# A change to a kernel

A Trainium2 kernel in raw Bass. Each change is traced through the code before it is run; then its result is given, and at the end why.

## The inputs

From the reference program:

~~~python
kernel_name = 'mk_macaron_d2_jaxref_r8_3e36d1'
~~~

The reference program's inputs, by name, type and shape:

~~~text
L0_attn_x: float32 [8, 256, 128]
L0_attn_Wqkv: float32 [384, 128]
L0_attn_Wout: float32 [128, 128]
L0_attn_bout: float32 [128]
L0_ffn_gate_w: float32 [128, 8]
L0_ffn_w1: float32 [8, 128, 512]
L0_ffn_w2: float32 [8, 512, 128]
L1_attn_W_q: float32 [128, 128]
L1_attn_b_q: float32 [128]
L1_attn_W_k: float32 [128, 128]
L1_attn_b_k: float32 [128]
L1_attn_W_v: float32 [128, 128]
L1_attn_b_v: float32 [128]
L1_attn_W_o: float32 [128, 128]
L1_attn_b_o: float32 [128]
L1_attn_rel_k_table: float32 [5, 8]
L1_attn_rel_v_table: float32 [5, 8]
L1_ffn_gate_W: float32 [8, 128]
L1_ffn_w1_e: float32 [8, 128, 512]
L1_ffn_w3_e: float32 [8, 128, 512]
L1_ffn_w2_e: float32 [8, 512, 128]
L1_ffn_w1_s: float32 [8, 128, 64]
L1_ffn_w3_s: float32 [8, 128, 64]
L1_ffn_w2_s: float32 [8, 64, 128]
~~~

## The kernel

This version passes the check below. Parts that the changes do not touch are left out, as marked.

~~~python
from contextlib import ExitStack
import numpy as np
import concourse.bass as bass
from concourse import mybir
FP32 = mybir.dt.float32
BF16 = mybir.dt.bfloat16
FP32R = mybir.dt.float32r
I32 = mybir.dt.int32
U32 = mybir.dt.uint32
ALU = mybir.AluOpType
ACT = mybir.ActivationFunctionType
AX = mybir.AxisListType
P = 128
B, S, D = 8, 256, 128
TPB = S // P
T = B * TPB
# ... lines 17 to 21 left out
GROUP = 4
# ... lines 23 to 25 left out
FETCHED = 12
SLOTS = 16
# ... lines 28 to 66 left out
        self.left = self.sb("probs_left", [P, T, E])
# ... lines 68 to 77 left out
        views, at = {}, 0
# ... lines 79 to 98 left out
        self.sem, self.base = net.shared(name)
        net.counts[name] = self.base + 16 * many
    def at(self, n):
        return self.base + 16 * n
class Chain:
    def __init__(self, eng, sem, base=0):
        self.eng, self.sem, self.base, self.n = eng, sem, base, 0
# ... lines 106 to 109 left out
    def then_wait(self, ins):
        self.eng.wait_ge(self.sem, self(ins))
class Tally:
    def __init__(self, net, name, per, turns=B):
        self.sem, self.base = net.shared(name)
        self.new = self.base == 0
        self.per = per
        net.counts[name] = self.base + turns * per
    def prime(self, eng):
        if self.new:
            eng.sem_inc(self.sem, 1)
    def at(self, n, k):
        return n * self.per + (self.base + k + 1)
class Spread:
    def __init__(self, net, name):
        self.net = net
# ... lines 126 to 131 left out
    def vector(self, dve, g):
        net, v = self.net, self.net.nc.vector
        tiles = range(g * GROUP, (g + 1) * GROUP)
# ... lines 135 to 144 left out
        at = slice(g * GROUP, (g + 1) * GROUP)
        v.tensor_scalar_add(net.vareps[:, at], net.mv[:, at, 1], EPS).then_inc(self.var_ready, 1)
    def gpsimd(self, pool, groups=range(T // GROUP)):
        net = self.net
        for g in groups:
            pool.wait_ge(self.var_ready, self.var_at + g + 1)
            at = slice(g * GROUP, (g + 1) * GROUP)
            net.nc.gpsimd.tensor_tensor(net.rstd[:, at], net.vareps[:, at], net.minus_half[:, at],
                                        ALU.pow).then_inc(self.rstd_ready, 1)
    def wait(self, dve, g):
        dve.wait_ge(self.rstd_ready, self.rstd_at + g + 1)
class Front:
    def __init__(self, net, name, gate_w, normed, early):
        self.net, self.gate_w, self.normed, self.early = net, gate_w, normed, early
        groups = T // GROUP - early
        self.spread = Spread(net, name)
# ... lines 161 to 184 left out
    def early_rows(self, pool, g):
        self.spread.gpsimd(pool, range(g, g + 1))
        self.spread.wait(pool, g)
# ... lines 188 to 191 left out
        net = self.net
# ... lines 193 to 199 left out
        net, nc = self.net, self.net.nc
# ... lines 201 to 204 left out
        net, at = self.net, self.columns(g)
# ... lines 206 to 214 left out
        net = self.net
        return net.nc.tensor.matmul(net.bank[7][:, t * E:(t + 1) * E], net.xnT[:, t * P:(t + 1) * P], self.gate_w,
                                    start=True, stop=True)
    def vector(self, dve, chain, unit):
        net, v = self.net, self.net.nc.vector
# ... lines 220 to 228 left out
        for g in range(first, groups):
            if g + 1 < groups:
                self.spread.vector(dve, g + 1)
            self.spread.wait(dve, g)
# ... lines 233 to 251 left out
        net, nc = self.net, self.net.nc
# ... lines 253 to 258 left out
        net = self.net
# ... lines 260 to 262 left out
        net = self.net
# ... lines 264 to 283 left out
    at = slice(t, t + 1)
    return ops.tensor_scalar(dst, net.x[:, at, :].rearrange("p a d -> p (a d)"), net.mv[:, at, 0],
                                       net.rstd[:, at], ALU.subtract, ALU.mult)
class ExpertChoice:
    def __init__(self, net, name, gate_w, w1, w2, loaded, weights=None, attention=None):
        self.net, self.gate_w, self.w1, self.w2, self.weights = net, gate_w, w1, w2, weights
        self.before = net.ready
# ... lines 291 to 303 left out
        self.turned = Tally(net, "choice_turned", 1, HALVES)
# ... lines 305 to 313 left out
        self.spread = Tally(net, "choice_spread", E // 2, pairs)
# ... lines 315 to 321 left out
        net.ready = (self.added.sem, self.added.at(pairs, 0))
# ... lines 323 to 338 left out
    def largest_logits(self, dve, h):
        net, v, at = self.net, self.net.nc.vector, self.tiles_of(h)
# ... lines 341 to 344 left out
        v.tensor_tensor(net.logit[:, at, :], lg, net.rmax[:, at].unsqueeze(2).to_broadcast([P, HALF, E]),
                        ALU.subtract).then_inc(self.logit.sem, 1)
    def probabilities(self, dve, h):
        net, v, at, chain = self.net, self.net.nc.vector, self.tiles_of(h), self.chains[h]
# ... lines 349 to 351 left out
        chain.then_wait(v.tensor_tensor(net.prob[:, at, :], net.prob[:, at, :],
                                        net.rsum[:, at].unsqueeze(2).to_broadcast([P, HALF, E]), ALU.mult))
# ... lines 354 to 356 left out
        net, v = self.net, self.net.nc.vector
# ... lines 358 to 360 left out
        net, v, chain = self.net, self.net.nc.vector, self.chains[h]
# ... lines 362 to 365 left out
    def positions(self, dve, h):
        net, v, chain = self.net, self.net.nc.vector, self.chains[h]
        chain(v.scalar_tensor_tensor(net.gateT[:, :], net.leftT[:, :], 0.0, net.probT[:, :], ALU.is_lt, ALU.mult))
# ... lines 369 to 371 left out
        chain.then_wait(v.tensor_tensor(net.posT[:, :], net.probT[:, :], net.leftT[:, :], ALU.mult))
        v.tensor_copy(net.posTb[h], net.posT[:, :]).then_inc(self.picked.sem, 1)
        assert chain.n == self.router_steps.per, chain.n
    def gates_and_positions(self, dve, h):
        net, v, at = self.net, self.net.nc.vector, self.tiles_of(h)
        dve.wait_ge(self.turned.sem, self.turned.at(h, 1))
# ... lines 378 to 382 left out
    def prime_vector(self, dve):
        for t in (self.xn, self.logit, self.router_steps, self.picked, self.routed, self.prepared,
                  self.spread, self.summed, self.added):
            t.prime(dve)
    def vector(self, dve):
        net, v = self.net, self.net.nc.vector
# ... lines 389 to 403 left out
        def prepare_tile(i, q):
# ... lines 405 to 408 left out
            v.tensor_tensor(net.pick[:, q, :, :], pos.unsqueeze(2).to_broadcast([P, E, CAP]),
                            net.numbers[:, :].unsqueeze(1).to_broadcast([P, E, CAP]), ALU.is_equal
# ... lines 411 to 415 left out
        def spread(i, e):
# ... lines 417 to 419 left out
            v.tensor_scalar(net.back[:, both, :], net.bank[6].rearrange("p (a k) -> p a k", a=2),
                            net.number_col[:, :], None, ALU.is_equal).then_inc(self.spread.sem, 1)
        def add(i, e):
# ... lines 423 to 425 left out
            for q in range(4):
                t = i * 4 + q
                at = slice(t, t + 1) if isinstance(t, int) else bass.ds(t, 1)
                z = net.bank[4 + q // 2][:, (q % 2) * D:(q % 2 + 1) * D]
                if e == 0:
                    ins = v.tensor_scalar(net.acc[:, q, :], z, net.gate[:, at, e], None, ALU.mult)
                else:
                    ins = v.scalar_tensor_tensor(net.acc[:, q, :], z, net.gate[:, at, e], net.acc[:, q, :],
                                                 ALU.mult, ALU.add)
# ... lines 435 to 455 left out
        def experts(i, more):
            for e in range(E + 2):
                if e < E and e % 2 == 0:
                    spread(i, e)
# ... lines 460 to 479 left out
            at = slice(i * 4, i * 4 + 4) if isinstance(i, int) else bass.ds(i * 4, 4)
            v.scalar_tensor_tensor(net.x[:, at, :], net.accb[:, :, :], 0.5, net.x[:, at, :], ALU.mult,
# ... lines 482 to 484 left out
        net, g = self.net, self.net.nc.gpsimd
# ... lines 486 to 497 left out
    def gpsimd(self, pool):
        self.split_rows(pool, 0)
        self.group_front(pool, 1, 0)
        self.group_front(pool, 1, 1)
        self.split_rows(pool, 1)
# ... lines 503 to 521 left out
        at = self.tiles_of(h)
# ... lines 523 to 525 left out
    def prime_scalar(self, act):
        for t in (self.xnT, self.exps, self.xgT, self.hidden, self.ycopied):
            t.prime(act)
    def scalar(self, act):
        net, nc = self.net, self.net.nc
# ... lines 531 to 572 left out
        net = self.net
# ... lines 574 to 581 left out
        net = self.net
# ... lines 583 to 589 left out
        net = self.net
        pe.wait_ge(self.router_steps.sem, self.router_steps.at(h, 5))
        pr = net.gate[:, self.tiles_of(h), :].rearrange("p t e -> p (t e)")
        for tt in range(TPB):
# ... lines 594 to 596 left out
    def turn_choice(self, pe, h):
        net = self.net
# ... lines 599 to 603 left out
        ins.then_inc(self.turned.sem, 1)
    def prime_tensor(self, pe):
        for t in (self.xnT_psum, self.logits, self.probT_psum, self.turned, self.gathered, self.bcast,
                  self.up, self.down, self.combined):
            t.prime(pe)
    def tensor(self, pe):
        net, nc, mm = self.net, self.net.nc, self.net.nc.tensor.matmul
# ... lines 611 to 620 left out
        def gather(i):
            pe.wait_ge(self.spread.sem, self.spread.at(i, 0))
# ... lines 623 to 633 left out
        def broadcast(i, e):
# ... lines 635 to 639 left out
            pe.wait_ge(self.spread.sem, self.spread.at(i, e // 2))
# ... lines 641 to 657 left out
        def combine(i, e):
            pe.wait_ge(self.ycopied.sem, self.ycopied.at(i, e + 1))
            pe.wait_ge(self.spread.sem, self.spread.at(i, e // 2 + 1))
# ... lines 661 to 692 left out
def choice_buffers(net):
# ... lines 694 to 697 left out
    net.shared_upper = net.late_rounded[:, net.choice_at + CHOICE_WORDS - 2 * F:]
    net.rowsels = v["row_selectors"].rearrange("r (i m) -> r i m", i=2)
    net.posTb = [v["pick_number_T_bf16"][:, h * S:(h + 1) * S] for h in range(HALVES)]
    net.posT = v["pick_number_T"]
    front = net.kv2[:, :, :, :, :].rearrange("p a b c d -> p (a b c d)"), net.xnT
    net.half_normed = [f[:, 0:HALF * D].rearrange("p (t d) -> p t d", t=HALF) for f in front]
    net.half_xnT = [f[:, HALF * D:2 * HALF * D] for f in front]
    net.probT, net.leftT, net.gateT = v["prob_T"], v["left_T"], v["gate_T"]
    net.pos = v["pick_number"].rearrange("p (t e) -> p t e", e=E)
    net.y = v["pick_results"].rearrange("p (a d) -> p a d", a=2)
    net.xnq = net.prod2[:, :, :, :].rearrange("p a b d -> p (a b) d")
    net.pick = net.xnT_upper.rearrange("p (q e k) -> p q e k", q=4, e=E)
    parts = net.xnT_lower[:, 0:2 * 4 * D].rearrange("p (i q d) -> p i q d", i=2, q=4)
    net.xnq_upper, net.xnq_lower = parts[:, 0], parts[:, 1]
    third = net.choice_at // 3
    net.back = net.late[:, third:2 * third].rearrange("p (a k) -> p a k", a=4)
    net.xgT = net.late[:, 2 * third:3 * third].rearrange("p (e b k) -> p e b k", e=E, b=2)
    net.numbers = net.sb("numbers_row", [P, CAP])
    net.number_col = net.sb("numbers_column", [P, 1])
    net.choice_steps = net.sem("choice_constants_steps")
    net.choice_const = net.sem("choice_constants_ready")
# ... lines 719 to 731 left out
        ins = g.affine_select(out=part, in_=part, compare_op=ALU.is_equal, fill=0.0, base=-2 * E * i,
                              pattern=[[-1, E], [-E, 2], [0, CAP]], channel_multiplier=1)
# ... lines 734 to 738 left out
    at = T * D
    net.normed_rows = v["normed"].rearrange("p (t d) -> p t d", t=T)
    net.back_rows = net.late[:, 0:T * TOP * D].rearrange("p (t k d) -> p t k d", t=T, k=TOP)
    after = T * D + 2 * 2 * P
    net.block_rows = net.late[:, after:after + FETCHED * D].rearrange("p (s d) -> p s d", s=FETCHED)
    net.block_T = net.late_rounded[:, at:at + 4 * P].rearrange("p (i s k) -> p i s k", i=2, s=2)
    net.at_row = v["at_row"].rearrange("p (s k) -> p s k", s=RING)
    net.in_block = v["in_block"].rearrange("p (c i b) -> p c i b", c=T * TOP, i=2)
    net.which_block = net.xnT[:, 0:T * TOP * BLOCKS].rearrange("p (c b) -> p c b", c=T * TOP)
    net.results = net.xnT[:, 0:SLOTS * D].rearrange("p (s d) -> p s d", s=SLOTS)
    net.hidden = net.hid[:, 0].rearrange("p (s f) k -> p s (f k)", s=2)
    net.hiddenT = net.hid[:, 1].rearrange("p (s f) k -> p s f k", s=2)
    net.place = net.sb("row_places", [P, T, TOP], U32)
    small = net.v[:, :, :, :].rearrange("p a b d -> p (a b d)")
    net.choice_gate = small[:, 0:32].rearrange("p (t k) -> p t k", k=TOP)
    net.choice_block = small[:, 32:64].rearrange("p (t k) -> p t k", k=TOP)
    net.choice_row = small[:, 64:96].rearrange("p (t k) -> p t k", k=TOP)
    net.choice_parts = small[:, 96:160].bitcast(U32).rearrange("p (i t k) -> p i t k", i=2, k=TOP)
    net.sorted = small[:, 160:160 + 2 * BLOCKS].rearrange("p (i b) -> p i b", i=2)
    net.source = small[:, 240:240 + BLOCKS].bitcast(U32)
    net.empty = small[:, 280:280 + BLOCKS]
    net.target = small[:, 320:320 + BLOCKS].bitcast(U32)
    net.chosen = net.sb("chosen_bf16", [P, T, E], BF16)
    net.blocks = net.sb("blocks_by_expert", [P, E])
    net.block_end = net.sb("block_ends", [P, E])
    net.expert_of = net.sb("expert_of_block", [1, BLOCKS], I32)
# ... lines 765 to 802 left out
class TokenChoice:
    def __init__(self, net, name, gate_w, w2, weights, expert=None):
# ... lines 805 to 829 left out
        self.turned = Tally(net, "tokens_turned", n, 1)
# ... lines 831 to 844 left out
    def sync(self, sp):
# ... lines 846 to 851 left out
        for slot, landed in enumerate(self.returned):
            sp.wait_ge(landed.sem, landed.at(len(range(slot, BLOCKS, SLOTS))))
# ... lines 854 to 858 left out
    def prime_vector(self, dve):
        for t in (self.front.xn, self.front.lower, self.front.logit, self.router_steps, self.selected, self.placed,
                  self.experts, self.gated, self.out, self.rows_lower, self.at_row, self.indexed, self.added):
            t.prime(dve)
    def vector(self, dve):
# ... lines 864 to 869 left out
        def gated(i):
            dve.wait_ge(self.act.sem, self.act.at(0, i + 1))
            dve.wait_ge(self.up.sem, self.up.at(0, 2 * i + 2))
            dve.wait_ge(self.turned.sem, self.turned.at(0, max(i - 1, 0)))
            v.tensor_tensor(net.hidden[:, i % 2, :], net.sil[:, i % 2, :], net.bank[2 + i % 2],
                            ALU.mult).then_inc(self.gated.sem, 1)
# ... lines 876 to 879 left out
        def out(i):
# ... lines 881 to 883 left out
            if kind == "shared":
                v.scalar_tensor_tensor(net.x[:, n, :], y, SHARED, net.x[:, n, :], ALU.mult,
                                       ALU.add).then_inc(self.out.sem, 1)
                return
            slot, turn = n % SLOTS, n // SLOTS
            if turn:
                dve.wait_ge(self.returned[slot].sem, self.returned[slot].at(turn))
            v.tensor_scalar(net.results[:, slot, :], y, net.sorted[:, 1, n:n + 1], None,
                            ALU.mult).then_inc(self.out.sem, 1)
# ... lines 893 to 900 left out
        def at_rows(r):
# ... lines 902 to 904 left out
            v.tensor_tensor(net.at_row[:, :, :], net.row_numbers[:, :].unsqueeze(1).to_broadcast([P, RING, P]),
                            row.unsqueeze(2).to_broadcast([P, RING, P]), ALU.is_equal).then_inc(self.at_row.sem, 1)
# ... lines 907 to 927 left out
        for g in range(groups):
# ... lines 929 to 934 left out
            if attention and g == 1:
                dve.wait_ge(*self.group_done(0))
                attention.spread.vector(dve, 0)
            if attention and g == 2:
                attention.spread.wait(dve, 0)
# ... lines 940 to 947 left out
    def token_choice(self, dve, chain, unit):
# ... lines 949 to 957 left out
        for t in range(T):
            ins = v.match_replace(net.left[:, t, :], net.top8[:, t, :], net.prob[:, t, :], TAKEN)
        chain.then_wait(ins)
        v.tensor_scalar(net.chosen[:, :, :], net.left[:, :, :], 0.0, None, ALU.is_lt).then_inc(self.selected.sem, 1)
        unit(0)
        taken = net.logit
        chain(v.tensor_scalar(taken[:, :, :], net.left[:, :, :], 0.0, None, ALU.is_lt))
        chain.then_wait(v.tensor_scalar(net.left[:, :, :], net.left[:, :, :], 0.0, 0.25, ALU.is_lt, ALU.mult))
        chain(v.tensor_tensor(net.gate[:, :, :], net.left[:, :, :], net.prob[:, :, :], ALU.mult))
# ... lines 967 to 970 left out
        chain.then_wait(v.tensor_tensor_scan(temp[1], net.resume[:, :, :].rearrange("p e t -> p (e t)"), temp[0], 0.0,
                                             ALU.mult, ALU.add))
        chain(v.tensor_tensor(by_expert[2], by_expert[1][:, :, T - 1:T].to_broadcast([P, E, T]),
                              net.block_sizes[:, :].unsqueeze(1).to_broadcast([P, E, T]), ALU.is_gt))
# ... lines 975 to 979 left out
        chain.then_wait(v.scalar_tensor_tensor(by_expert[0], net.blocks[:, :].unsqueeze(2).to_broadcast([P, E, T]),
                                               float(P), by_expert[0], ALU.mult, ALU.add))
# ... lines 982 to 984 left out
        chain.then_wait(v.tensor_tensor(by_tile[1], by_tile[1], taken[:, :, :], ALU.mult))
# ... lines 986 to 995 left out
        chain.then_wait(v.tensor_tensor(by_tile[2], by_tile[1], later[:, :].unsqueeze(2).to_broadcast([P, T, E]),
                                        ALU.is_equal))
        chain.then_wait(v.tensor_tensor(by_tile[2], by_tile[2], net.gate[:, :, :], ALU.mult))
# ... lines 999 to 1002 left out
    def in_blocks(self, dve, chain, r):
        net, v = self.net, self.net.nc.vector
        at, every = slice(r * RING, (r + 1) * RING), [P, RING, BLOCKS]
        flat = lambda c: c[:, :, :].rearrange("p t k -> p (t k)")[:, at].unsqueeze(2).to_broadcast(every)
        chain.then_wait(v.tensor_tensor(net.which_block[:, at, :], net.block_numbers[:, :].unsqueeze(1).to_broadcast(every),
                                        flat(net.choice_block), ALU.is_equal))
        v.tensor_tensor(net.in_block[:, at, 0, :], net.which_block[:, at, :], flat(net.choice_number), ALU.mult)
        v.tensor_tensor(net.in_block[:, at, 1, :], net.which_block[:, at, :], flat(net.choice_gate),
                        ALU.mult).then_inc(self.placed.sem, 1)
    def block_experts(self, dve, chain):
        net, v = self.net, self.net.nc.vector
        after = net.accb[0:1, :, :].rearrange("p a d -> p (a d)")[:, 0:BLOCKS * E].rearrange("p (n e) -> p n e", e=E)
        chain.then_wait(v.tensor_tensor(after, net.block_numbers[0:1, :].unsqueeze(2).to_broadcast([1, BLOCKS, E]),
                                        net.block_end[0:1, :].unsqueeze(1).to_broadcast([1, BLOCKS, E]), ALU.is_ge))
        number = net.acc[0:1, 0, 0:BLOCKS]
        chain.then_wait(v.reduce_sum(number, after, AX.X))
        v.tensor_scalar(net.expert_of[:, :], number, float(E - 1), float(F), ALU.min,
                        ALU.mult).then_inc(self.experts.sem, 1)
    def block_sources(self, dve, chain):
# ... lines 1022 to 1026 left out
        chain(v.tensor_scalar(net.empty[:, :], choice, 0.0, float(NOWHERE), ALU.is_equal, ALU.mult))
# ... lines 1028 to 1031 left out
    def gpsimd(self, pool):
        net, g = self.net, self.net.nc.gpsimd
        self.front.spread.gpsimd(pool, range(self.front.early, T // GROUP))
        def fetch(b):
            slot = b % FETCHED
            if b >= FETCHED:
                pool.wait_ge(self.rowsT.sem, self.rowsT.at(0, b - FETCHED + 1))
            source = bass.IndirectOffsetOnAxis(ap=net.source[:, b:b + 1], axis=0)
            g.indirect_dma_start(net.block_rows[:, slot, :], None, self.token_rows, source
                                 ).then_inc(self.fetched[slot].sem, 16)
        for landed in self.stored:
            pool.wait_ge(landed.sem, landed.at(1))
        pool.wait_ge(self.indexed.sem, self.indexed.at(0, 1))
        for b in range(FETCHED):
            fetch(b)
        for b in range(BLOCKS):
            slot = b % SLOTS
            pool.wait_ge(self.out.sem, self.out.at(0, self.first_block + b + 1))
            target = bass.IndirectOffsetOnAxis(ap=net.target[:, b:b + 1], axis=0)
            g.indirect_dma_start(self.result_rows, target, net.results[:, slot, :], None,
                                 bounds_check=T * P * TOP - 1, oob_is_err=False).then_inc(self.returned[slot].sem, 16)
            if b + FETCHED < BLOCKS:
                fetch(b + FETCHED)
    def prime_scalar(self, act):
        for t in (self.front.xnT, self.front.exps, self.act, self.hidT, self.rows_upper):
            t.prime(act)
    def scalar(self, act):
# ... lines 1059 to 1066 left out
        def hidden_T(i):
            act.wait_ge(self.turned.sem, self.turned.at(0, i + 1))
# ... lines 1069 to 1089 left out
    def prime_tensor(self, pe):
        for t in (self.front.xnT_psum, self.front.logits, self.counted, self.up, self.turned, self.down, self.rowsT,
                  self.moved):
            t.prime(pe)
    def tensor(self, pe):
# ... lines 1095 to 1136 left out
        def turn_rows(b):
            slot = b % FETCHED
            pe.wait_ge(self.fetched[slot].sem, self.fetched[slot].at(b // FETCHED + 1))
            pe.wait_ge(self.rows_lower.sem, self.rows_lower.at(0, b))
            nc.tensor.transpose(net.bank[7][:, 0:P], net.block_rows[:, slot, :],
                                net.ident[:, :]).then_inc(self.rowsT.sem, 1)
        def turn_hidden(i):
# ... lines 1144 to 1148 left out
            ins.then_inc(self.turned.sem, 1)
# ... lines 1150 to 1196 left out
class Attention:
    def __init__(self, net, name, rel, w, tokens=None):
        self.net, self.name, self.rel, self.w = net, name, rel, w
# ... lines 1200 to 1204 left out
        self.pairs = ((0, 0), (1, 0), (1, 1)) if rel else ((0, 0), (1, 1))
        self.units = [(qt, kt, u) for qt, kt in self.pairs for u in range(2)]
        nu = len(self.units)
        self.units_first = sum(1 for qt, _, _ in self.units if qt == 0)
        self.spread = Spread(net, name)
# ... lines 1210 to 1213 left out
        self.proj_read = Tally(net, "attn_proj_read", 2)
# ... lines 1215 to 1218 left out
        self.qkT = Tally(net, "attn_qkT", 4)
        self.a_scored = Tally(net, "attn_a_scored", nu)
        self.amax = Tally(net, "attn_amax", nu)
        self.mparts = Tally(net, "attn_mparts", 1)
        self.qTb = Tally(net, "attn_qTb", 2)
# ... lines 1224 to 1226 left out
        self.special = Tally(net, "attn_special", 1)
        self.pspecial = Tally(net, "attn_pspecial", 1)
        self.attended = Tally(net, "attn_attended", 2)
        self.oT_psum = Tally(net, "attn_oT_psum", 1)
        self.oT = Tally(net, "attn_oT", 1)
# ... lines 1232 to 1241 stand in the diff
    def permute(self, copy, dst, src, back=False):
        if self.rel:
            return copy(dst[:, 0:S], src[:, 0:S])
        for tt in range(TPB):
            runs = ((slice(tt * P, tt * P + 120), slice(tt * 120, tt * 120 + 120)),
# ... lines 1247 to 1254 left out
    def turns(self, eng, first, step):
        first()
        for n in range(B):
            step(n, n % 2, n + 1 < B, n + 2 < B)
# ... lines 1259 to 1267 left out
    def prime_vector(self, dve):
        for t in (self.xn, self.proj_read, self.parts, self.stacks, self.amax, self.mparts, self.special, self.attended,
                  self.added, self.vready, self.front_steps, self.max_steps, self.back_steps):
            t.prime(dve)
    def vector(self, dve):
# ... lines 1273 to 1275 left out
        if not self.begun:
            self.spread.vector(dve, 0)
            self.spread.wait(dve, 0)
        def project(n, b, tt, chain):
            dve.wait_ge(self.proj.sem, self.proj.at(n, tt + 1))
            main, shifted = self.projected(n, tt)
            if self.rel:
                chain(v.tensor_tensor(net.qk[:, tt, :], main[:, 0:2 * D], net.add_far[:, 0:2 * D], ALU.add))
                chain(v.tensor_tensor(net.v[:, b, tt, :], main[:, 2 * D:3 * D], net.add_far[:, 2 * D:3 * D], ALU.add))
                chain(v.tensor_tensor(net.kv2[:, b, tt, 0, :], main[:, D:3 * D], net.add_self[:, :], ALU.add))
                v.tensor_tensor(net.kv2[:, b, tt, 1, :], shifted[:, 0:2 * D], net.add_prev[:, :],
                                ALU.add).then_inc(self.proj_read.sem, 1)
            else:
                chain(v.tensor_copy(net.qk[:, tt, :], main[:, 0:2 * D]))
                v.tensor_copy(net.v[:, b, tt, :], main[:, 2 * D:3 * D]).then_inc(self.proj_read.sem, 1)
        def split(n, b, chain, between=lambda: None, then=lambda: None):
            dve.wait_ge(self.proj_read.sem, self.proj_read.at(n, 2))
            chain.then_wait(v.tensor_copy(net.part[:, 0], net.qk[:, :, :]))
            chain.then_wait(v.tensor_tensor(net.rest[:, :, :], net.qk[:, :, :], net.part[:, 0], ALU.subtract))
# ... lines 1295 to 1300 left out
            for tt in range(TPB):
                slots = net.qs[:, b, tt, :, 0:48].rearrange("p h (s d) -> p h s d", d=HD)
                for i, (first, many) in enumerate(SPLIT_Q):
                    q = net.part[:, i, tt, 0:D].rearrange("p (h d) -> p h d", d=HD).unsqueeze(2)
                    v.tensor_copy(slots[:, :, first:first + many, :], q.to_broadcast([P, H, many, HD]))
                slots = net.ks[:, tt, :, 0:48].rearrange("p h (s d) -> p h s d", d=HD)
                for i, first, many, step in SPLIT_K:
                    k = net.part[:, i, tt, D:2 * D].rearrange("p (h d) -> p h d", d=HD).unsqueeze(2)
                    ins = v.tensor_copy(slots[:, :, first:first + (many - 1) * step + 1:step, :],
                                        k.to_broadcast([P, H, many, HD]))
                ins.then_inc(self.stacks.sem, 1)
        def special_scores(n, b, chain):
# ... lines 1313 to 1322 stand in the diff
            chain.then_wait(v.tensor_scalar(sp[:, 0, 1, :], sp[:, 0, 1, :], net.first_row[:, :], None, ALU.add))
        def special_values(n, b, chain):
            sp = net.sp[:, b]
            dve.wait_ge(self.pspecial.sem, self.pspecial.at(n, 1))
            if self.rel:
                for tt in range(TPB):
                    v2 = net.kv2[:, b, tt, :, D:2 * D].rearrange("p b (h d) -> p b h d", d=HD)
                    ins = v.tensor_tensor(net.prod2[:, tt, :, :].rearrange("p b (h d) -> p b h d", d=HD), v2,
                                          sp[:, tt, :, :].unsqueeze(3).to_broadcast([P, 2, H, HD]), ALU.mult)
# ... lines 1332 to 1335 left out
            else:
                chain.then_wait(v.tensor_scalar(net.spsum[:, :, :], sp[:, :, 0, :], 12.0, None, ALU.mult))
        def largest(n, a):
            qt, kt, u = self.units[a]
            dve.wait_ge(self.a_scored.sem, self.a_scored.at(n, a + 1))
            out = net.mx[:, int(kt != qt), qt, :].rearrange("p (j r) -> p r j", r=2)[:, :, 4 * u:4 * u + 4]
            v.reduce_max(out, net.scores[:, 0].rearrange("p r (j k) -> p r j k", j=4), AX.X).then_inc(self.amax.sem, 1)
        def maximum(n, b, chain):
# ... lines 1344 to 1346 left out
            if self.rel:
# ... lines 1348 to 1352 left out
            v.tensor_scalar(net.mneg[:, :, :], m, -1.0, None, ALU.mult)
            mrow = [net.qs[:, b, :, :, 48 + i] for i in range(3)]
            chain.then_wait(v.tensor_scalar(mrow[0], m, -1.0, None, ALU.mult))
# ... lines 1356 to 1358 left out
            if self.rel:
                ins = v.tensor_tensor(sp, sp, net.mneg[:, :, :].unsqueeze(2).to_broadcast([P, TPB, 2, H]), ALU.add)
# ... lines 1361 to 1363 left out
        def finish(n, qt, chain):
            dve.wait_ge(self.pv_tokens.sem, self.pv_tokens.at(n, qt + 1))
            pv = net.bank[6 + qt].rearrange("p (h s) -> p h s", s=VS)
            den = net.den[:, qt, :]
            chain.then_wait(v.tensor_tensor(den, pv[:, :, HD], net.spsum[:, qt, :], ALU.add))
            chain.then_wait(v.reciprocal(den, den))
            o = net.att[:, qt, :].rearrange("p (h d) -> p h d", d=HD)
            src = pv[:, :, 0:HD]
            if self.rel:
                chain.then_wait(v.tensor_tensor(o, src, net.prod2[:, qt, 0, :].rearrange("p (h d) -> p h d", d=HD),
                                                ALU.add))
                src = o
            v.tensor_tensor(o, src, den.unsqueeze(2).to_broadcast([P, H, HD]),
                            ALU.mult).then_inc(self.attended.sem, 1)
        def add(n):
            dve.wait_ge(self.y.sem, self.y.at(n, 1))
            dve.wait_ge(self.biased.sem, self.biased.at(n, 1))
            at = slice(n * TPB, (n + 1) * TPB) if isinstance(n, int) else bass.ds(n * TPB, TPB)
# ... lines 1382 to 1384 left out
        def values(n, b):
            if isinstance(n, int) and n == 0:
# ... lines 1387 to 1395 left out
        def first():
            if not self.begun:
                self.normalise(dve, 0)
            front = chain_of(self.front_steps, 0)
            dve.wait_ge(net.att_const, 1)
            for g in range(1, 3):
                self.spread.vector(dve, g)
# ... lines 1403 to 1407 left out
            assert front.n == self.front_steps.per, front.n
            self.spread.vector(dve, T // GROUP - 1)
            project_and_maximise(0, 0)
            values(0, 0)
            self.spread.wait(dve, T // GROUP - 1)
        def project_and_maximise(n, b, with_max=True, with_front=True, then=lambda: None, late=lambda: None):
            most = len(self.units)
            if with_front:
                front = chain_of(self.front_steps, n + 1)
            maxima = iter(range(most))
            def some(many):
                for _ in range(many if with_max else 0):
# ... lines 1420 to 1422 left out
            if with_front:
                project(n + 1, 1 - b, 0, front)
            some(1)
            if with_front:
# ... lines 1427 to 1430 left out
                assert front.n == self.front_steps.per, front.n
            for a in maxima if with_max else ():
                largest(n, a)
            then()
            if with_max:
# ... lines 1436 to 1438 left out
        def step(n, b, with_max, with_front):
            back = chain_of(self.back_steps, n)
            if with_front:
                self.normalise(dve, n + 2)
            special_values(n, b, back)
            if self.follow and n in (B - 4, B - 3):
                k = n - (B - 4)
                dve.wait_ge(self.added.sem, self.added.at(2 * k + 1, 1))
                self.follow.statistics(dve, 0, k)
            if self.follow and n == B - 1:
# ... lines 1449 to 1452 left out
            late = (lambda: None) if isinstance(n, int) and n == 0 else (lambda: add(n - 1))
            def then():
                if self.follow and n == B - 1:
                    self.follow.best_eight(dve, 0, range(3, 6))
                finish(n, 0, back)
                if self.follow and n == B - 1:
                    self.follow.best_eight(dve, 0, range(6, 7))
                finish(n, 1, back)
            project_and_maximise(n + 1, 1 - b, with_max, with_front, then, late)
            if with_max:
                values(n + 1, 1 - b)
            assert back.n == self.back_steps.per, back.n
            if self.follow and n == B - 1:
                self.follow.best_eight(dve, 0, range(7, 8))
                self.follow.positions(dve, 0)
            if not with_max:
                add(n)
        self.turns(dve, first, step)
# ... lines 1471 to 1477 stand in the diff
                self.follow.group_front(pool, 0, 0)
            xt = net.x[:, n * TPB:(n + 1) * TPB, :]
# ... lines 1480 to 1485 stand in the diff
    def prime_scalar(self, act):
        for t in (self.xnT, self.qkT, self.qTb, self.exps, self.pspecial, self.pvT, self.oT):
            t.prime(act)
    def scalar(self, act):
        net, nc = self.net, self.net.nc
        def normed(n):
            act.wait_ge(self.xnT_psum.sem, self.xnT_psum.at(n, 1))
            self.permute(nc.scalar.copy, net.xnTb[:, 1:1 + S], net.bank[4][:, 0:S]).then_inc(self.xnT.sem, 1)
        def stacked(n, b, groups):
            for g in groups:
# ... lines 1496 to 1503 stand in the diff
        def special(n, b):
            act.wait_ge(self.special.sem, self.special.at(n, 1))
            sp = net.sp[:, b] if self.rel else net.sp[:, b, :, 0, :]
            nc.scalar.activation(sp, sp, ACT.Exp).then_inc(self.pspecial.sem, 1)
        def exponentials(n):
            for i in range(len(self.units)):
# ... lines 1510 to 1512 left out
                if i == self.units_first:
                    by_head(n, 0)
                if self.follow and n == B - 2 and i < 2:
                    self.follow.copy_group(act, 0, i)
            by_head(n, 1)
        def by_head(n, qt):
            act.wait_ge(self.pv.sem, self.pv.at(n, (self.units_first, len(self.units))[qt]))
            nc.scalar.copy(net.pvT[:, qt, :], net.bank[6 + qt]).then_inc(self.pvT.sem, 1)
        def turned(n):
            act.wait_ge(self.oT_psum.sem, self.oT_psum.at(n, 1))
            self.permute(nc.scalar.copy, net.oT[:, :], net.bank[5][:, S:2 * S], back=True).then_inc(self.oT.sem, 1)
        def first():
            for n in range(2):
# ... lines 1526 to 1539 stand in the diff
            if not with_max:
                turned(n)
        self.turns(act, first, step)
    def prime_tensor(self, pe):
        for t in (self.xnT_psum, self.proj, self.stackT, self.stackTm, self.a_scored, self.b_scored, self.pv,
                  self.pv_tokens, self.oT_psum, self.y):
            t.prime(pe)
    def tensor(self, pe):
        net, nc, mm = self.net, self.net.nc, self.net.nc.tensor.matmul
        w = self.w
# ... lines 1550 to 1562 stand in the diff
                    ins = mm(net.scores[:, slot, r, jj * P:(jj + 1) * P], left[rows, 4 * u + jj, :],
                             right[rows, 4 * u + jj, :], start=not mask, stop=(not mask or jj == 3),
                             skip_group_check=True)
            return ins
        def turn_normed(n):
            pe.wait_ge(self.xn.sem, self.xn.at(n, 1))
            pe.wait_ge(self.qkT.sem, self.qkT.at(n, 0))
# ... lines 1570 to 1572 left out
        def project(n, tt):
            pe.wait_ge(self.xnT.sem, self.xnT.at(n, 1))
            main, shifted = self.projected(n, tt)
            pe.wait_ge(self.proj_read.sem, self.proj_read.at(n, tt if n else 0))
            ins = mm(main[:, 0:3 * D], net.xnTb[:, 1 + tt * P:1 + (tt + 1) * P], w["qkv"],
                     start=True, stop=True)
            if self.rel:
                if tt == 0 and not (isinstance(n, int) and n < 3):
# ... lines 1581 to 1589 left out
        def stacks(n, b, groups):
            for g in groups:
                if g % 2 == 0:
                    pe.wait_ge(self.stacks.sem, self.stacks.at(n, g // 2 + 1))
                if g == 0:
                    pe.wait_ge(self.proj_read.sem, self.proj_read.at(n, 2))
                if g == 1 and not (isinstance(n, int) and n < 3):
                    pe.wait_ge(self.added.sem, self.added.at(n - 3, 1))
                if g >= 2:
                    pe.wait_ge(self.qkT.sem, self.qkT.at(n, g - 1))
                src = (net.qs[:, b, 0], net.ks[:, 0], net.qs[:, b, 1], net.ks[:, 1])[g]
# ... lines 1601 to 1614 stand in the diff
            pe.wait_ge(self.mparts.sem, self.mparts.at(n, 1))
            pe.wait_ge(self.attended.sem, self.attended.at(n, 0))
            for tt in range(TPB):
                turn_stack(net.qs[:, b, tt], net.bankb[6 + tt]).then_inc(self.stackTm.sem, 1)
        def values(n, b, i):
            qt, kt, u = self.units[i]
# ... lines 1621 to 1623 left out
            first = i == 0 or self.units[i - 1][0] != qt
            for jj in range(4):
                for r in range(2):
                    h = 2 * (4 * u + jj) + r
                    rows, cols = slice(32 * (h % 4), 32 * (h % 4) + VS), slice(h // 4 * P, (h // 4 + 1) * P)
                    ins = mm(net.bank[6 + qt][rows, cols], net.vaug[:, kt, h, :],
                             net.pT[:, i % 2, r, jj * P:(jj + 1) * P], start=(first and jj < 2),
                             stop=(kt == qt and u == 1 and jj >= 2), skip_group_check=True)
            ins.then_inc(self.pv.sem, 1)
        def by_token(n, qt):
            pe.wait_ge(self.pvT.sem, self.pvT.at(n, qt + 1))
            for c in range(H // 4):
                ins = nc.tensor.transpose(net.bank[6 + qt][:, c * P:(c + 1) * P], net.pvT[:, qt, c * P:(c + 1) * P],
                                          net.ident[:, :])
            ins.then_inc(self.pv_tokens.sem, 1)
        def turn_attended(n):
            pe.wait_ge(self.attended.sem, self.attended.at(n, 2))
            if not (isinstance(n, int) and n + 2 >= B):
                pe.wait_ge(self.qkT.sem, self.qkT.at(n + 2, 4))
            for tt in range(TPB):
                ins = nc.tensor.transpose(net.bank[5][:, S + tt * P:S + (tt + 1) * P], net.att[:, tt, :],
                                          net.ident[:, :])
            ins.then_inc(self.oT_psum.sem, 1)
        def output(n):
            pe.wait_ge(self.oT.sem, self.oT.at(n, 1))
            for tt in range(TPB):
                y = net.bank[5][:, S + tt * D:S + (tt + 1) * D]
                ins = mm(y, net.oT[:, tt * P:(tt + 1) * P], w["out"], start=True, stop=True)
            ins.then_inc(self.y.sem, 1)
        def first():
            turn_normed(0)
            project(0, 0)
            project(0, 1)
            stacks(0, 0, range(4))
            turn_normed(1)
            for a in range(nu):
                query_scores(0, 0, a)
# ... lines 1661 to 1679 stand in the diff
                query_scores(n + 1, 1 - b, 1)
            if with_front:
                project(n + 2, 1)
            for i in range(nu):
                if i + 1 < nu:
                    key_scores(n, b, i + 1)
                values(n, b, i)
                if with_max and i + 2 < nu:
                    query_scores(n + 1, 1 - b, i + 2)
                if self.follow and n == B - 2 and i == 0:
                    pe.wait_ge(self.added.sem, self.added.at(n - 1, 1))
                    self.follow.turn_group(pe, 0, 1)
                if i == self.units_first:
                    by_token(n, 0)
            if with_front:
                stacks(n + 2, b, (0, 1))
            by_token(n, 1)
            if with_front:
# ... lines 1698 to 1706 stand in the diff
                self.follow.turn_choice(pe, 0)
        self.turns(pe, first, step)
def attention_buffers(net):
    sb = net.sb
    net.xnTb = sb("normed_T_batch", [P, 1 + S])
    block, lower = net.sb_twice("attention_front", [P, 9 * S])
    v = net.carve(block, dict(q_k=(P, TPB * 2 * D, FP32), bf16_parts=(P, 3 * TPB * 2 * D, BF16),
                              split_rest=(P, TPB * 2 * D, FP32), special_products=(P, TPB * 2 * D, FP32)))
    net.qk = v["q_k"].rearrange("p (t c) -> p t c", t=TPB)
    net.part = v["bf16_parts"].rearrange("p (i t c) -> p i t c", i=3, t=TPB)
    net.rest = v["split_rest"].rearrange("p (t c) -> p t c", t=TPB)
    net.prod = v["special_products"].rearrange("p (t a d) -> p t a d", t=TPB, a=2)
# ... lines 1719 to 1724 left out
    net.kv2, upper = net.sb_twice("kv_self_and_previous", [P, 2, TPB, 2, 2 * D])
# ... lines 1726 to 1732 left out
    net.qT = net.hid[:, 0].rearrange("p a b -> p (a b)").bitcast(BF16).rearrange("p (t u k) -> p t u k", t=TPB, k=P)
# ... lines 1734 to 1736 left out
    net.kT = net.late[:, stacks:3 * stacks].bitcast(BF16).rearrange("p (b t u k) -> p b t u k", b=2, t=TPB, k=P)
# ... lines 1738 to 1755 left out
def attention_constants(net, block_gpsimd):
# ... lines 1757 to 1780 left out
    chain.then_wait(g.tensor_scalar(far[:, 0:D], net.bias[:, 0:D], SCALE, None, ALU.mult))
    for kv in range(2):
        b = net.bias[:, (1 + kv) * D:(2 + kv) * D].rearrange("p (h d) -> p h d", d=HD)
        for row, dst in ((0, far[:, (1 + kv) * D:(2 + kv) * D]), (1, net.add_prev[:, kv * D:(kv + 1) * D]),
                         (2, net.add_self[:, kv * D:(kv + 1) * D])):
            ins = g.tensor_tensor(dst.rearrange("p (h d) -> p h d", d=HD), b,
                                  net.table[:, kv, row, :].unsqueeze(1).to_broadcast([P, H, HD]), ALU.add)
    for q in (net.wqkv0[:, 0:D], net.wqkv1[:, 0:D]):
        ins = g.tensor_scalar(q, q, SCALE, None, ALU.mult)
    chain.then_wait(ins)
def attention_mask(net, dve):
# ... lines 1792 to 1795 left out
    for tt in range(TPB):
        v.tensor_copy(net.ks[:, tt, :, MASKED], patches.unsqueeze(1).to_broadcast([P, H, 7]))
        for b in range(2):
            ins = v.tensor_scalar(net.qs[:, b, tt, :, MASKED], patches.unsqueeze(1).to_broadcast([P, H, 7]), -1.0,
                                  -NEG, ALU.add, ALU.mult)
# ... lines 1801 to 1804 left out
def build(nc, x, l0_qkv, l0_out, l0_bout, l1_q, l1_k, l1_v, l1_bq, l1_bk, l1_bv, l1_out, l1_bout, rel_k, rel_v,
          l0_gate, l0_w1, l0_w2, l1_gate, l1_w1, l1_w3, l1_w2, l1_s1, l1_s3, l1_s2, out, stages=range(6)):
    with ExitStack() as ctx:
# ... lines 1808 to 1830 left out
        patched = dict(qkv=net.wqkv0[:, :], out=l0_wout[:, :], bias=l0_bias[:, :], loaded=(att_loaded, 4 * 16),
                       mask=(None, None), maskT=(None, None))
        causal = dict(qkv=net.wqkv1[:, :], out=l1_wout[:, :], bias=l1_bias[:, :], loaded=(att_loaded, 4 * 16),
                      mask=((slice(P - 1, P), net.causal[:, 0, P - 1:P]), (slice(0, P), net.causal[:, 1, :])),
# ... lines 1835 to 1850 left out
        first_attention = next((stage for stage in made if isinstance(stage, Attention)), None)
        block = ctx.enter_context(nc.Block())
        @block.sync
        def _(sp):
# ... lines 1855 to 1866 left out
            for i, b in enumerate((l1_bq, l1_bk, l1_bv)):
                sp.dma_start(net.bias[:, i * D:(i + 1) * D], row(b).to_broadcast([P, D])).then_inc(net.biases, 16)
            for i, t in enumerate((rel_k, rel_v)):
                sp.dma_start(net.table[:, i, :, :].rearrange("p r d -> p (r d)"),
                             row(t.rearrange("r d -> (r d)")[0:3 * HD]).to_broadcast([P, 3 * HD])
# ... lines 1872 to 1874 left out
            sp.dma_start(l0_bias[:, :], row(l0_bout).to_broadcast([P, D])).then_inc(att_loaded, 16)
            sp.dma_start(l1_bias[:, :], row(l1_bout).to_broadcast([P, D])).then_inc(att_loaded, 16)
# ... lines 1877 to 1882 left out
            tokens = [stage for stage in made if isinstance(stage, TokenChoice)]
# ... lines 1884 to 1892 left out
        def _(pool):
# ... lines 1894 to 1900 left out
            made[0].split_steps.prime(pool)
# ... lines 1902 to 1907 left out
            for stage in made[1:]:
                stage.gpsimd(pool)
                if isinstance(stage, ExpertChoice):
# ... lines 1911 to 1939 left out
def kernel(**inputs):
# ... lines 1941 to 1949 left out
    out = nc.dram_tensor("out_x", (B, S, D), FP32, kind="ExternalOutput").ap()
# ... lines 1951 to 1953 left out
~~~

## The check

Each version is built for the chip and then run in the instruction-level simulator with its race detector on. The run must end, and the outputs must be finite and agree with the reference within bounds. A version can fail by a data race, a semaphore race, a deadlock, NaN or inf, wrong values, a read of memory that it has not written, or a refusal by the build. The simulator fills memory that was never written with NaN and refuses most reads of bytes that still belong to an earlier tile.

## Change 1, to the kernel above

~~~diff
--- before.py
+++ after.py
@@ -1232,10 +1232,11 @@
         self.y = Tally(net, "attn_y", 1)
         self.added = Tally(net, "attn_added", 1)
         self.biased = Tally(net, "attn_biased", 1)
-        self.front_steps = Tally(net, "attn_front_steps", 12 if rel else 5)
+        self.front_steps = Tally(net, "attn_front_steps", 11 if rel else 5)
         self.max_steps = Tally(net, "attn_max_steps", 6 if rel else 4)
         self.back_steps = Tally(net, "attn_back_steps", 9 if rel else 5)
         self.vready = Tally(net, "attn_vready", 1)
+        self.products = Tally(net, "attn_products", 1)
         self.pvT = Tally(net, "attn_pvT", 2)
         self.pv_tokens = Tally(net, "attn_pv_tokens", 2)
         net.ready = (self.added.sem, self.added.at(B, 0))
@@ -1313,10 +1314,7 @@
             if not self.rel:
                 return
             sp = net.sp[:, b]
-            for tt in range(TPB):
-                ins = v.tensor_tensor(net.prod[:, tt, :, :], net.kv2[:, b, tt, :, 0:D],
-                                      net.qk[:, tt, 0:D].unsqueeze(1).to_broadcast([P, 2, D]), ALU.mult)
-            chain.then_wait(ins)
+            dve.wait_ge(self.products.sem, self.products.at(n, 1))
             chain.then_wait(v.reduce_sum(
                 sp.rearrange("p a b h -> p (a b h)"),
                 net.prod[:, :, :, :].rearrange("p a b (h d) -> p (a b h) d", d=HD), AX.X))
@@ -1471,7 +1469,20 @@
     def gpsimd(self, pool):
         net, g = self.net, self.net.nc.gpsimd
         self.biased.prime(pool)
-        self.spread.gpsimd(pool)
+        self.products.prime(pool)
+        def products(n, b):
+            pool.wait_ge(self.proj_read.sem, self.proj_read.at(n, 2))
+            for tt in range(TPB):
+                ins = g.tensor_tensor(net.prod[:, tt, :, :], net.kv2[:, b, tt, :, 0:D],
+                                      net.qk[:, tt, 0:D].unsqueeze(1).to_broadcast([P, 2, D]), ALU.mult)
+            ins.then_inc(self.products.sem, 1)
+        if self.rel:
+            self.spread.gpsimd(pool, range(3))
+            products(0, 0)
+            self.spread.gpsimd(pool, range(3, T // GROUP))
+            products(1, 1)
+        else:
+            self.spread.gpsimd(pool)
         pool.wait_ge(*self.w["loaded"])
         for n in range(B):
             if self.follow and n == B - 1:
@@ -1480,6 +1491,8 @@
             pool.wait_ge(self.xn.sem, self.xn.at(n, 1))
             g.tensor_tensor(xt, xt, self.w["bias"].unsqueeze(1).to_broadcast([P, TPB, D]),
                             ALU.add).then_inc(self.biased.sem, 1)
+            if self.rel and n + 2 < B:
+                products(n + 2, n % 2)
         if self.follow:
             self.follow.group_front(pool, 0, 1)
             pool.wait_ge(self.stacks.sem, self.stacks.at(B - 1, 2))
@@ -1496,8 +1509,8 @@
                 dst = (net.qT[:, 0], net.kT[:, b, 0], net.qT[:, 1], net.kT[:, b, 1])[g]
                 act.wait_ge(self.stackT.sem, self.stackT.at(n, g + 1))
                 nc.scalar.copy(dst.rearrange("p j t -> p (j t)"), net.bankb[4 + g % 2]).then_inc(self.qkT.sem, 1)
-        def shifted_queries(n):
-            for tt in range(TPB):
+        def shifted_queries(n, tiles):
+            for tt in tiles:
                 act.wait_ge(self.stackTm.sem, self.stackTm.at(n, tt + 1))
                 nc.scalar.copy(net.qTm[:, tt].rearrange("p j t -> p (j t)"), net.bankb[6 + tt]
                                ).then_inc(self.qTb.sem, 1)
@@ -1526,14 +1539,15 @@
                 normed(n)
                 stacked(n, n, range(4))
         def step(n, b, with_max, with_front):
+            if not (isinstance(n, int) and n == 0):
+                turned(n - 1)
             special(n, b)
             if self.follow and n == B - 1:
                 self.follow.exponentials(act, 0)
-            shifted_queries(n)
-            if not (isinstance(n, int) and n == 0):
-                turned(n - 1)
+            shifted_queries(n, (0,))
             if with_front:
                 normed(n + 2)
+            shifted_queries(n, (1,))
             exponentials(n)
             if with_front:
                 stacked(n + 2, b, range(4))
@@ -1550,13 +1564,14 @@
         nu = len(self.units)
         pe.wait_ge(net.att_const, 1)
         pe.wait_ge(*w["loaded"])
-        def score(slot, left, right, u, mask):
+        def score(slot, left, right, u, mask, operands=lambda: None):
             for r in range(2 if mask else 0):
                 bank = net.scores[:, slot, r, :]
                 cols, m = mask
                 out = bank.rearrange("p (j k) -> p j k", j=4)[:, :, cols]
                 mm(out, net.identb[:, :], m.unsqueeze(1).to_broadcast([P, 4, m.shape[1]]), start=True, stop=False,
                    skip_group_check=True)
+            operands()
             for jj in range(4):
                 for r in range(2):
                     rows = slice(64 * r, 64 * r + 64)
@@ -1601,14 +1616,15 @@
                 turn_stack(src, net.bankb[4 + g % 2]).then_inc(self.stackT.sem, 1)
         def query_scores(n, b, a):
             qt, kt, u = self.units[a]
-            if a == 0:
-                pe.wait_ge(self.qkT.sem, self.qkT.at(n, 4))
+            def turned():
+                if a == 0:
+                    pe.wait_ge(self.qkT.sem, self.qkT.at(n, 4))
             pe.wait_ge(self.amax.sem, self.amax.at(n, a))
-            score(0, net.qT[:, qt], net.kT[:, b, kt], u, w["mask"][kt == qt]).then_inc(self.a_scored.sem, 1)
+            score(0, net.qT[:, qt], net.kT[:, b, kt], u, w["mask"][kt == qt], turned).then_inc(self.a_scored.sem, 1)
         def key_scores(n, b, i):
             qt, kt, u = self.units[i]
-            if i == 0:
-                pe.wait_ge(self.qTb.sem, self.qTb.at(n, 2))
+            if i in (0, self.units_first):
+                pe.wait_ge(self.qTb.sem, self.qTb.at(n, qt + 1))
             pe.wait_ge(self.exps.sem, self.exps.at(n, i))
             score(1, net.kT[:, b, kt], net.qTm[:, qt], u, w["maskT"][kt == qt]).then_inc(self.b_scored.sem, 1)
         def shifted_queries(n, b):
@@ -1661,19 +1677,18 @@
                 if a < TPB:
                     project(1, a)
             stacks(1, 1, range(4))
+            query_scores(1, 1, 0)
             shifted_queries(0, 0)
         def step(n, b, with_max, with_front):
-            if with_max:
-                query_scores(n + 1, 1 - b, 0)
             if with_front:
                 turn_normed(n + 2)
+            if not (isinstance(n, int) and n == 0):
+                output(n - 1)
             if self.follow and n == B - 1:
                 self.follow.turn_probabilities(pe, 0)
             key_scores(n, b, 0)
             if self.follow and n == B - 2:
                 self.follow.turn_group(pe, 0, 0)
-            if not (isinstance(n, int) and n == 0):
-                output(n - 1)
             if with_front:
                 project(n + 2, 0)
             if with_max:
@@ -1698,9 +1713,11 @@
                 stacks(n + 2, b, (2, 3))
             if self.follow and n == B - 2:
                 self.follow.router_logits(pe, 0)
+            turn_attended(n)
+            if with_front:
+                query_scores(n + 2, b, 0)
             if with_max:
                 shifted_queries(n + 1, 1 - b)
-            turn_attended(n)
             if not with_max:
                 output(n)
             if self.follow and n == B - 1:
~~~

### Trace

1. Hunks in order.
 - `front_steps` drops from 12 to 11 for rel, and a shared tally `attn_products` is created in every Attention.
 - `special_scores` (DVE) loses the two multiplies into `net.prod` and waits on `products`.
 - Pool gets `products(n, b)`, reading `kv2[:, b]` and `qk` and writing `prod`, with `spread.gpsimd` split as 0..2 and 3 for rel.
 - ACT's `shifted_queries` takes `tiles`, and ACT's step runs `turned(n - 1)` first and `normed(n + 2)` between the two tiles.
 - PE's `score` takes an `operands` callback, and `key_scores` waits for one query tile at a time.
 - PE's order changes: `query_scores(1, 1, 0)` in `first`, `output(n - 1)` earlier, `turn_attended(n)` and `query_scores(n + 2, b, 0)` before `shifted_queries(n + 1, ...)`.

2. Does 11 fit? The removed block had one counted call, `chain.then_wait(ins)`, since the loop's multiplies only set `ins`. One counted step fewer gives 11. The new `dve.wait_ge` is not counted. The non-rel value 5 is untouched because that path returns earlier. This agrees.

3. Are the Pool operands legal? `prod`, `kv2` and `qk` are SBUF buffers, and the op is an ordinary two-input elementwise multiply. No PSUM is involved, so the Trainium skill's bar on GpSimd touching PSUM is not met. Shapes [P, 2, D] match on all three.

4. Are the bytes ready, and safe to overwrite?
 - `products(n, b)` waits `proj_read.at(n, 2)`, whose second increment is on the last DVE add of `project(n, 1)`. The earlier `qk` and `kv2` writes precede it on the strict FIFO DVE queue.
 - `qk` is next written by DVE's `project(n + 1, ...)`, after DVE has passed `products.at(n, 1)`.
 - `prod` is next written by `products(n + 1)`, which needs `proj_read.at(n + 1, 2)`. DVE issues that after the `reduce_sum` that `chain.then_wait` completed.
 - Cores and partitions: each product reads only its own partitions.
 So the data side closes.

5. Does Pool's order close a cycle within a rel stage? Pool handles groups 0, 1, 2, then `products(0, 0)`, then group 3. DVE issues `spread.vector` for 1 and 2 before the front of batch 0, and group 3 only after the front's assert. Pool's wait for group 3 therefore comes after the product that DVE may be waiting for. `products(1, 1)` needs `project(1, ...)`, inside `project_and_maximise(0, 0)`, after group 3's variance. A middle trip, n=3: Pool adds the bias for 3, then waits for `proj_read.at(5, 2)`, made in DVE's step 3. DVE needs bias 3 only in `add(3)`, in step 4. Last trips: n=5 makes products(7), and n=6 and 7 make none. No cycle by order alone.

6. Do the numbers agree across stages? A Tally takes `self.sem, self.base = net.shared(name)` and then executes
 `net.counts[name] = self.base + turns * per`.
 With `Tally(net, "attn_products", 1)`, turns is B = 8, so each Attention reserves 8 counts whether rel or not. The wait value is `n * self.per + (self.base + k + 1)`.
 In a non-rel Attention, Pool takes `else: self.spread.gpsimd(pool)`, and the loop's call is guarded by `if self.rel and n + 2 < B`. `ins.then_inc(self.products.sem, 1)` therefore never runs there. Only `self.products.prime(pool)` may add one, if the stage is new.

7. Which stage is first? The construction of `made` is left out, but the printed names speak plainly. `patched` uses `wqkv0`, `l0_wout` and masks `(None, None)`. `causal` uses `wqkv1`, `l1_wout` and two masks. The pair (1, 0) exists only for rel, and the off-diagonal mask entry only in `causal`. So rel is layer 1 and non-rel is layer 0, and the layers come in that order in the argument list and in the names.
 The body of `shared` is also left out. Its base must be what `counts` holds, since `new` is `base == 0` and `at` adds the base to later stages' waits.

8. By hand:
 - Layer 0: base 0, new, `counts["attn_products"]` = 8. Pool's prime makes the semaphore 1, and no products run.
 - Layer 1: base 8, not new, so no prime. `products(0, 0)` raises the semaphore from 1 to 2.
 - DVE's `special_scores(0, 0)` waits for `products.at(0, 1)` = 0 + 8 + 1 + 1 = 10.
 Pool can add one more only through `products(1, 1)`. Before it stands group 3, whose `var_ready` comes from DVE's `spread.vector(dve, T // GROUP - 1)`, behind the stuck wait. DVE waits for 10 with 2 reached, and Pool waits for DVE. Even all eight products would reach only 9.
 Other tallies avoid this because the printed increments run in both kinds of attention, as `proj_read` is incremented in both branches of `project`, or because `per` is set by kind.

9. Could something earlier fail, in layer 0's reordered ACT and PE streams?
 - `output(n - 1)` waits `oT.at(n - 1, 1)`, and ACT's `turned(n - 1)` is now first in the step, needing only the previous step's `turn_attended`. No cycle.
 - ACT's `normed(n + 2)` needs PE's `turn_normed(n + 2)`, issued before `output` and `key_scores`. That one needs DVE's normalise at the start of step n.
 - `key_scores` at i=0 waits qTb count 1 and at `units_first` count 2. Each reads only `qTm[:, qt]`, so the split fits.

10. The early `query_scores(n + 2, b, 0)` waits `amax.at(n + 2, 0)`, meaning all score reads of n + 1 are over, before it writes slot 0. It waits `qkT.at(n + 2, 4)` before reading qT and kT. The mask matmuls that now come before the second wait read only constants. DVE runs `largest` for n + 1 before `then()`, whose `finish` feeds `turn_attended(n)`. No cycle there.
 Bank 5: `turn_attended` waits `qkT.at(n + 2, 4)`, so ACT has read the stacks out of it. The next stack into bank 5 waits for `added`, which follows DVE's read of y. These close.

11. Weighing: the reorderings on PE and ACT hold in the printed lines, and the Pool buffers are ordered. The tally shared between the two attentions is not matched by increments in the non-rel one, so the first product wait in layer 1 asks for 10 where 2 is reachable. That is certain on every schedule, provided the non-rel attention comes first. The forecast is a hang at DVE's `special_scores(0, 0)` in the rel attention.

Verdict before the run: it deadlocks (chance of passing: 7 in 100).

### Result

The version deadlocked.

~~~text
DeadlockException: Deadlock detected!
simulate(): machine quiescent with 49 timeline(s) still parked — deadlock:
  core 0 I-108: parked on SemWait { wait: SyncWait { sync_type: semaphore, id: 183, ant_name: Some("front_xn"), wait_mode: sem_ge_imm, wait_value: Some(3), wait_reg: None }, receive_overhead_ns: 0 }
  core 0 I-12940: parked on SemWait { wait: SyncWait { sync_type: semaphore, id: 162, ant_name: Some("attn_amax"), wait_mode: sem_ge_imm, wait_value: Some(34), wait_reg: None }, receive_overhead_ns: 29 }
  core 0 I-3475: parked on SemWait { wait: SyncWait { sync_type: semaphore, id: 180, ant_name: Some("attn_products"), wait_mode: sem_ge_imm, wait_value: Some(10), wait_reg: None }, receive_overhead_ns: 7 }
[cut]
~~~

## Trying a fix

Step 8 already found this fault. The cut message parks I-3475 on `attn_products` at 10: the 8 counts reserved by the non-rel attention plus 2. Apart from the prime, that attention never increments. Only rel should create and prime the tally; reserving zero turns would prime it twice.

~~~diff
--- before.py
+++ after.py
@@ -1237,5 +1237,6 @@
         self.back_steps = Tally(net, "attn_back_steps", 9 if rel else 5)
         self.vready = Tally(net, "attn_vready", 1)
-        self.products = Tally(net, "attn_products", 1)
+        if rel:
+            self.products = Tally(net, "attn_products", 1)
         self.pvT = Tally(net, "attn_pvT", 2)
         self.pv_tokens = Tally(net, "attn_pv_tokens", 2)
@@ -1470,5 +1471,6 @@
         net, g = self.net, self.net.nc.gpsimd
         self.biased.prime(pool)
-        self.products.prime(pool)
+        if self.rel:
+            self.products.prime(pool)
         def products(n, b):
             pool.wait_ge(self.proj_read.sem, self.proj_read.at(n, 2))
~~~

The rel attention becomes the first user of `attn_products`, with base 0 and one prime. The first product raises the semaphore to 2, which is what `products.at(0, 1)` then asks for, and batch 7 asks for 9, the total reached. The non-rel paths never touch the attribute. The remaining risk is a PSUM or buffer race in the reordered PE and ACT streams, whose bank choices are partly left out and which the hang hid. The printed waits favour a pass. Chance of passing: 86 in 100.

The patched version passed the check.

The run confirms that, with the tally reserved and primed by the rel attention alone, the check passes; it was not run on a chip. The patch cures the fault and gives up no part of the change. The pass covers the PE and ACT reorderings together, so it proves no single hunk alone. That zero turns "would prime it twice" rests on the left-out body of `shared`, so it is only likely.

## Why change 1 failed

A wait needs as many increments as its value counts, the reserved ones included. That rule comes from the code's arithmetic in `Tally.__init__` and `at`, and the message bears it out. Before the change the multiplies were ordered by `front_steps`, whose `per` was set by kind, 12 for rel and 5 otherwise. A chip would hang too (not run): the Trainium skill's page on debugging hangs lists unsatisfiable semaphore waits as a cause.

The trace in hindsight. The forecast was right, and steps 6 and 8 decided it. Steps 6 and 7 leaned on left-out lines, the body of `shared` and the order of `made`; the 10 supports both, since it equals base 8 plus 2, and the 34 agrees, with base 4 × 8 = 32. Step 8's place for group 3's variance is supported by `assert front.n == self.front_steps.per`, printed before that `spread.vector`. The reorderings of steps 9 and 10 stand unchanged in the patched version, which ran clean in the simulator only.

To carry over. When a change adds a counter that shares its name and running base across stages, check that every stage which reserves counts ahead of a later stage's waits also makes that many increments, including the stage kind that skips the new work; a stage that makes none should reserve none.
